# A change to a kernel

A Trainium2 kernel in Tile. Each change is traced through the code before it is run; then its result is given, and at the end why.

## The inputs

From the reference program:

~~~python
kernel_name = 'mk_adaln_ffn_d2_seqx_r8_82e8f0'
~~~

The reference program's inputs, by name, type and shape:

~~~text
x: float32 [8, 128, 512]
itok_B_0_7: int32 [8]
itok_B_3_7: int32 [8]
L0_cond_W: float32 [512, 512]
L0_cond_Wr: float32 [8, 512]
L0_cond_A: float32 [8, 16, 512]
L0_cond_B: float32 [8, 512, 16]
L0_ffn_qweight_gu: uint32 [64, 2752]
L0_ffn_qzeros_gu: uint32 [4, 344]
L0_ffn_scales_gu: float32 [4, 2752]
L0_ffn_g_idx_gu: int32 [512]
L0_ffn_qweight_down: uint32 [172, 512]
L0_ffn_qzeros_down: uint32 [10, 64]
L0_ffn_scales_down: float32 [10, 512]
L0_ffn_g_idx_down: int32 [1376]
L1_cond_weight: float32 [8, 512, 512]
L1_ffn_ln_w: float32 [512]
L1_ffn_gate_w: float32 [1792, 512]
L1_ffn_up_w: float32 [1792, 512]
L1_ffn_down_w: float32 [512, 1792]
~~~

## The kernel

This version passes the check below.

~~~python
from contextlib import ExitStack
import numpy as np
import concourse.bacc as bacc
import concourse.bass as bass
import concourse.tile as tile
from concourse import mybir
from concourse._compat import with_exitstack
from concourse.bass_utils import run_bass_kernel_spmd
from concourse.masks import make_identity
F32 = mybir.dt.float32
F32R = mybir.dt.float32r
I32 = mybir.dt.int32
U32 = mybir.dt.uint32
AF = mybir.ActivationFunctionType
ALU = mybir.AluOpType
P = 128
B, T, D = 8, 128, 512
NT = B * T
TB = 512
NTB = NT // TB
KC = D // P
E, R = 8, 16
LANG_BIAS = 5.0
SCALING = 2.0
RMS_EPS = 1e-5
INTER0 = 1376
NW = INTER0 // 8
NREM = NW - P
NREMF = 8 * NREM
NJ0 = 11
CH0 = [P] * 10 + [NREMF - 2 * P]
GROUPS0 = [(0, 4), (4, 8), (8, 11)]
NG_GU = 4
NG_D = 10
INTER1 = 1792
NJ1 = INTER1 // P
BLOCKS1 = [(0, 4), (4, 8), (8, 11), (11, 14)]
EPS = 2.0**-12
HSCALE = 1.0 - 2.0**-13
def rem_pieces(jj, width):
    at = 0
    while at < width:
        s, r = divmod(P * jj + at, NREM)
        n = min(NREM - r, width - at)
        yield s, r, r + n, at
        at += n
@with_exitstack
def adaln_ffn_kernel(ctx: ExitStack, tc: tile.TileContext, a, out):
    nc = tc.nc
    const = ctx.enter_context(tc.tile_pool(name="const", bufs=1, side="left"))
    work = ctx.enter_context(tc.tile_pool(name="work", bufs=3, side="left"))
    psum = ctx.enter_context(tc.tile_pool(name="psum", bufs=8, space=bass.MemoryType.PSUM))
    def bank(name):
        return psum.tile([P, 512], F32, tag="ps", name=name)
    xT = const.tile([P, KC, NT], F32, name="xT")
    aT = const.tile([P, KC, NT], F32, name="aT")
    gu_stack, wd_stack, cond_stack = ExitStack(), ExitStack(), ExitStack()
    gup = gu_stack.enter_context(tc.tile_pool(name="gup", bufs=1, side="left"))
    wdp = wd_stack.enter_context(tc.tile_pool(name="wdp", bufs=1, side="right"))
    cp = cond_stack.enter_context(tc.tile_pool(name="cond", bufs=1, side="right"))
    def split(x, hld, scaled=False):
        hi, lo, di = hld
        nc.scalar.activation(hi, x, AF.Copy, scale=HSCALE)
        low = x if scaled else lo.bitcast(F32)
        nc.gpsimd.tensor_tensor(x if scaled else lo, x, hi.bitcast(F32), ALU.subtract)
        if scaled:
            nc.scalar.activation(lo, x, AF.Copy, scale=1.0 / EPS)
        nc.vector.scalar_tensor_tensor(di, low, -1.0 / EPS, hi.bitcast(F32), ALU.mult, ALU.add)
    def products(banks, pairs):
        b0, b1 = banks
        n = len(pairs)
        for i, (w, r) in enumerate(pairs):
            nc.tensor.matmul(b0, lhsT=w[0], rhs=r[0], start=(i == 0), stop=False)
        for i, (w, r) in enumerate(pairs):
            nc.tensor.matmul(b1, lhsT=w[2], rhs=r[2], start=(i == 0), stop=(i == n - 1))
        for i, (w, r) in enumerate(pairs):
            nc.tensor.matmul(b0, lhsT=w[1], rhs=r[1], start=False, stop=(i == n - 1))
    def joined(out, banks, tmp, add=None):
        nc.scalar.activation(tmp, banks[1], AF.Copy, scale=-EPS)
        if add is not None:
            nc.gpsimd.tensor_tensor(tmp, tmp, add, ALU.add)
        nc.vector.scalar_tensor_tensor(out, banks[0], 1.0 + EPS, tmp, ALU.mult, ALU.add)
    g_idx = const.tile([P, KC + NJ0], I32, name="g_idx")
    nc.sync.dma_start(out=g_idx[:, :KC], in_=a["g_idx_gu"])
    nc.sync.dma_start(out=g_idx[:, KC:], in_=a["g_idx_d"])
    ids = const.tile([P, 2, B], I32, name="ids")
    nc.sync.dma_start(out=ids[:, 0, :], in_=a["ids0"].partition_broadcast(P))
    nc.sync.dma_start(out=ids[:, 1, :], in_=a["ids1"].partition_broadcast(P))
    wrT = cp.tile([P, KC, E], F32, name="wrT")
    nc.sync.dma_start(out=wrT, in_=a["WrT"])
    xsrc = a["xT"].rearrange("(c p) t -> p c t", p=P)
    aTw = cp.tile([P, KC, E * R], F32, name="aTw")
    wT = cp.tile([P, KC, D], F32, name="wT")
    bT = cp.tile([P, D], F32, name="bT")
    for c in range(KC):
        (nc.sync, nc.scalar)[c % 2].dma_start(out=xT[:, c, :], in_=xsrc[:, c, :])
    nc.scalar.dma_start(out=aTw, in_=a["AT"])
    nc.scalar.dma_start(out=wT, in_=a["WT"])
    nc.scalar.dma_start(out=bT, in_=a["BT"])
    qw = gup.tile([P, 2 * INTER0], U32, name="qw")
    nc.sync.dma_start(out=qw[0:64, :], in_=a["qw_gu"])
    nc.scalar.dma_start(out=qw[64:128, :], in_=a["qw_gu"])
    qwd = wdp.tile([P, D], U32, name="qwd")
    nc.sync.dma_start(out=qwd, in_=a["qw_d"][0:P, :])
    qwdr = wdp.tile([P, 3, D], U32, name="qwdr")
    nc.sync.dma_start(
        out=qwdr[:, 0:2, :], in_=a["qw_d_rem"][0 : 2 * P, :].rearrange("(j p) o -> p j o", p=P)
    )
    nc.sync.dma_start(out=qwdr[: CH0[10], 2, :], in_=a["qw_d_rem"][2 * P :, :])
    shr = wdp.tile([P, 3], U32, name="shr")
    nc.sync.dma_start(out=shr, in_=a["rem_shifts"])
    ln_w = const.tile([P, KC], F32, name="ln_w")
    nc.sync.dma_start(out=ln_w, in_=a["ln_w"])
    iota_p = const.tile([P, 1], I32, name="iota_p")
    nc.gpsimd.iota(iota_p, pattern=[[0, 1]], base=0, channel_multiplier=1)
    iota_e = const.tile([P, E], I32, name="iota_e")
    nc.gpsimd.iota(iota_e, pattern=[[1, E]], base=0, channel_multiplier=0)
    ident = const.tile([P, P], F32, name="ident")
    make_identity(nc, ident)
    eps = const.tile([P, 1], F32, name="eps")
    nc.gpsimd.memset(eps, RMS_EPS)
    def in_range(dst, src, n, name):
        wrap = const.tile(list(src.shape), F32, name=f"wrap_{name}")
        nc.vector.tensor_scalar(wrap, src, 0.0, float(n), ALU.is_lt, ALU.mult)
        nc.vector.tensor_tensor(wrap, wrap, src, ALU.add)
        nc.vector.tensor_scalar(dst, wrap, 0.0, float(n - 1), ALU.max, ALU.min)
    idx = const.tile([P, KC + NJ0], I32, name="idx")
    in_range(idx[:, :KC], g_idx[:, :KC], NG_GU, "gu")
    in_range(idx[:, KC:], g_idx[:, KC:], NG_D, "d")
    lora = const.tile([P, B], F32, name="lora")
    in_range(lora, ids[:, 1, :], E, "l1")
    row1 = const.tile([P, B], I32, name="row1")
    nc.vector.scalar_tensor_tensor(
        row1, lora, float(P), iota_p.to_broadcast([P, B]), ALU.mult, ALU.add
    )
    def gather(dst, table, at, n=P):
        nc.gpsimd.indirect_dma_start(
            out=dst,
            out_offset=None,
            in_=table,
            in_offset=bass.IndirectOffsetOnAxis(ap=at[:n, :], axis=0),
        )
    sg, qz = {}, gup.tile([P, KC, 2 * NW], U32, name="qz")
    def gather_scales(g):
        j0, j1 = GROUPS0[g]
        n = 2 * sum(CH0[j0:j1])
        sg[g] = gup.tile([P, KC, 1024], F32, tag="sg", bufs=2, name=f"sg{g}")
        for c in range(KC):
            gather(sg[g][:, c, :n], a[f"sc_gu{g}"], idx[:, c : c + 1])
    for c in range(KC):
        gather(qz[:, c, :], a["qz_gu"], idx[:, c : c + 1])
    gather_scales(0)
    gather_scales(1)
    wd = wdp.tile([P, NJ0, D], F32, name="wd")
    qzd = wdp.tile([P, NJ0, D // 8], U32, name="qzd")
    for k in range(NJ0):
        gather(qzd[: CH0[k], k, :], a["qz_d"], idx[:, KC + k : KC + k + 1], CH0[k])
        gather(wd[: CH0[k], k, :], a["sc_d"], idx[:, KC + k : KC + k + 1], CH0[k])
    pl = bank("logits")
    for b in range(B):
        for c in range(KC):
            nc.tensor.matmul(
                pl[:, b * E : (b + 1) * E],
                lhsT=xT[:, c, b * T : (b + 1) * T],
                rhs=wrT[:, c, :],
                start=(c == 0),
                stop=(c == KC - 1),
            )
    ebc = iota_e[:, None, :].to_broadcast([P, B, E])
    logits = cp.tile([P, B, E], F32, name="logits_sb")
    nc.vector.tensor_tensor(
        logits, ids[:, 0, :, None].to_broadcast([P, B, E]), ebc, ALU.is_equal
    )
    nc.vector.scalar_tensor_tensor(
        logits.rearrange("p b e -> p (b e)"),
        logits.rearrange("p b e -> p (b e)"),
        LANG_BIAS,
        pl[:, : B * E],
        ALU.mult,
        ALU.add,
    )
    top = cp.tile([P, B, 8], F32, name="top")
    topi = cp.tile([P, B, 8], U32, name="topi")
    for b in range(B):
        nc.vector.max(top[:, b, :], logits[:, b, :])
        nc.vector.max_index(topi[:, b, :], top[:, b, :], logits[:, b, :])
    w = cp.tile([P, 2, B, 1], F32, name="w")
    dif = cp.tile([P, B, 1], F32, name="dif")
    ex = cp.tile([P, B, 1], F32, name="ex")
    nc.vector.tensor_tensor(dif, top[:, :, 1:2], top[:, :, 0:1], ALU.subtract)
    nc.scalar.activation(ex, dif, AF.Exp)
    nc.vector.tensor_scalar(dif, ex, 1.0, None, ALU.add)
    nc.vector.reciprocal(dif, dif)
    nc.vector.tensor_scalar(w[:, 0], dif, SCALING, None, ALU.mult)
    nc.vector.tensor_tensor(w[:, 1], w[:, 0], ex, ALU.mult)
    gates = cp.tile([P, B, E], F32, name="gates")
    second = cp.tile([P, B, E], F32, name="second")
    for n, g in enumerate((gates, second)):
        nc.vector.tensor_tensor(g, topi[:, :, n : n + 1].to_broadcast([P, B, E]), ebc, ALU.is_equal)
        nc.vector.tensor_tensor(g, g, w[:, n].to_broadcast([P, B, E]), ALU.mult)
    nc.vector.tensor_tensor(gates, gates, second, ALU.add)
    gx = cp.tile([P, B * E, R], F32, name="gx")
    nc.vector.tensor_copy(
        gx, gates.rearrange("p b e -> p (b e)")[:, :, None].to_broadcast([P, B * E, R])
    )
    for tb in range(NTB):
        cols = slice(tb * TB, (tb + 1) * TB)
        ph = bank("h")
        for c in range(KC):
            nc.tensor.matmul(
                ph, lhsT=aTw[:, c, :], rhs=xT[:, c, cols], start=(c == 0), stop=(c == KC - 1)
            )
        base = []
        for m in range(KC):
            pb = bank("base")
            base.append(pb)
            for c in range(KC):
                nc.tensor.matmul(
                    pb, lhsT=wT[:, c, m * P : (m + 1) * P], rhs=xT[:, c, cols], start=(c == 0), stop=False
                )
        pg = bank("gT")
        for i in range(TB // T):
            b = tb * (TB // T) + i
            nc.tensor.transpose(
                pg[:, i * T : (i + 1) * T],
                gx[:, b * E : (b + 1) * E, :].rearrange("p e r -> p (e r)"),
                ident,
            )
        gT = cp.tile([P, TB], F32, tag="gT", bufs=2, name="gT_sb")
        nc.scalar.copy(gT, pg)
        hg = cp.tile([P, TB], F32, tag="hg", bufs=2, name="hg")
        nc.vector.tensor_tensor(hg, gT, ph, ALU.mult)
        for m in range(KC):
            nc.tensor.matmul(
                base[m], lhsT=bT[:, m * P : (m + 1) * P], rhs=hg, start=False, stop=True
            )
            nc.scalar.copy(aT[:, m, cols], base[m])
    cond_stack.close()
    nc.vector.tensor_scalar(qw[64:128, :], qw[64:128, :], 4, None, ALU.logical_shift_right)
    def nibble(dst, src, s):
        nc.vector.tensor_scalar(dst, src, 4 * s, 15, ALU.logical_shift_right, ALU.bitwise_and)
    def gate_up_weights(j):
        n = CH0[j]
        at = 2 * P * j
        wq = gup.tile([P, KC, 2 * n], U32, tag="wq", bufs=2, name="wq")
        zq = gup.tile([P, KC, 2 * n], U32, tag="zq", bufs=2, name="zq")
        wf = gup.tile([P, KC, 2 * n], F32, tag="wf", bufs=3, name="wf")
        for c in range(KC):
            nibble(wq[:, c, :], qw[:, at : at + 2 * n], 2 * c)
        if j < 8:
            nibble(zq, qz[:, :, : 2 * P], j)
        else:
            zv = zq.rearrange("p c (h n) -> p c h n", h=2)
            rem = qz[:, :, 2 * P :].rearrange("p c (h r) -> p c h r", h=2)
            for s, r0, r1, col in rem_pieces(j - 8, n):
                nibble(zv[:, :, :, col : col + r1 - r0], rem[:, :, :, r0:r1], s)
        nc.vector.scalar_tensor_tensor(wf, wq, 1.0, zq, ALU.subtract, ALU.subtract)
        g = next(i for i, (j0, j1) in enumerate(GROUPS0) if j0 <= j < j1)
        off = 2 * P * (j - GROUPS0[g][0])
        nc.vector.tensor_tensor(wf, wf, sg[g][:, :, off : off + 2 * n], ALU.mult)
        return wf
    def down_weights(k0, k1):
        n = CH0[k0]
        nk = k1 - k0
        wq = gup.tile([P, nk, D], U32, tag="wq", bufs=2, name="wqd")
        zq = gup.tile([P, nk, D], U32, tag="zq", bufs=2, name="zqd")
        t = gup.tile([P, nk, D], F32, tag="td", name="td")
        for k in range(k0, k1):
            if k < 8:
                nibble(wq[:, k - k0, :], qwd, k)
            else:
                nc.vector.tensor_tensor(
                    wq[:n, k - k0, :],
                    qwdr[:n, k - 8, :],
                    shr[:n, k - 8 : k - 7].to_broadcast([n, D]),
                    ALU.logical_shift_right,
                )
        if k0 >= 8:
            nc.vector.tensor_scalar(wq[:n], wq[:n], 15, None, ALU.bitwise_and)
        zv = zq.rearrange("p k (o s) -> p k o s", s=8)
        for s in range(8):
            nibble(zv[:n, :, :, s], qzd[:n, k0:k1, :], s)
        nc.vector.scalar_tensor_tensor(t[:n], wq[:n], 1.0, zq[:n], ALU.subtract, ALU.subtract)
        nc.vector.tensor_tensor(wd[:n, k0:k1, :], t[:n], wd[:n, k0:k1, :], ALU.mult)
    hp = wd_stack.enter_context(tc.tile_pool(name="h0", bufs=1, side="right"))
    h0 = hp.tile([P, NJ0, NT], F32, name="h0")
    def gate_up(wt, n, rhs, dst):
        for tb in range(NTB):
            cols = slice(tb * TB, (tb + 1) * TB)
            pg, pu = bank("gate"), bank("up")
            for half, ps in enumerate((pg, pu)):
                for c in range(KC):
                    nc.tensor.matmul(
                        ps[:n, :],
                        lhsT=wt[:, c, half * n : (half + 1) * n],
                        rhs=rhs[:, c, cols],
                        start=(c == 0),
                        stop=(c == KC - 1),
                    )
            s = work.tile([P, TB], F32, tag="t0", bufs=2, name="silu")
            nc.scalar.activation(s[:n, :], pg[:n, :], AF.Silu)
            nc.vector.tensor_tensor(dst[:n, cols], s[:n, :], pu[:n, :], ALU.mult)
    AHEAD = 2
    ready = {j: gate_up_weights(j) for j in range(AHEAD)}
    down_blocks = [(0, 2), (2, 4), (4, 6), (6, 8), (8, 10), (10, 11)]
    for j in range(NJ0):
        if j + AHEAD < NJ0:
            if j + AHEAD == GROUPS0[1][0]:
                gather_scales(2)
            ready[j + AHEAD] = gate_up_weights(j + AHEAD)
        gate_up(ready.pop(j), CH0[j], aT, h0[:, j, :])
        if 3 <= j < 3 + len(down_blocks):
            down_weights(*down_blocks[j - 3])
    gu_stack.close()
    l1 = ctx.enter_context(tc.tile_pool(name="l1", bufs=1, side="left"))
    ad_stack = ExitStack()
    ad = ad_stack.enter_context(tc.tile_pool(name="ad", bufs=1, side="left"))
    w1s, wgus = {}, {}
    def load_w1(b):
        w1s[b] = ad.tile([P, KC * D], F32, tag="w1", bufs=3, name="w1")
        gather(w1s[b], a["w1"], row1[:, b : b + 1])
    def load_wgu(j):
        wgus[j] = l1.tile([P, KC, 2 * P], F32, tag="wgu", bufs=2, name="wgu")
        nc.sync.dma_start(out=wgus[j], in_=a["wgu1"][j])
    for b in range(3):
        load_w1(b)
    nx3 = [l1.tile([P, KC, NT], F32R, name=f"nx{i}") for i in range(3)]
    for j in range(2):
        load_wgu(j)
    for tb in range(NTB):
        cols = slice(tb * TB, (tb + 1) * TB)
        for m in range(KC):
            ps = bank("down0")
            for k in range(NJ0):
                nc.tensor.matmul(
                    ps,
                    lhsT=wd[: CH0[k], k, m * P : (m + 1) * P],
                    rhs=h0[: CH0[k], k, cols],
                    start=(k == 0),
                    stop=(k == NJ0 - 1),
                )
            nc.vector.tensor_tensor(xT[:, m, cols], xT[:, m, cols], ps, ALU.add)
    wd_stack.close()
    f1 = ctx.enter_context(tc.tile_pool(name="f1", bufs=1, side="right"))
    def adapt(b):
        ps = bank("adapt")
        wt = w1s.pop(b)
        for c in range(KC):
            nc.tensor.matmul(
                ps,
                lhsT=xT[:, c, b * T : (b + 1) * T],
                rhs=wt[:, c * D : (c + 1) * D],
                start=(c == 0),
                stop=(c == KC - 1),
            )
        sq = ad.tile([P, D], F32, tag="sq", bufs=2, name="sq")
        ss = ad.tile([P, 1], F32, tag="ss", bufs=3, name="ss")
        nc.scalar.activation(sq, ps, AF.Square, accum_out=ss)
        nc.scalar.activation(ss, ss, AF.Sqrt, bias=eps, scale=1.0 / D)
        nc.vector.reciprocal(ss, ss)
        nx = ad.tile([P, D], F32, tag="nx", bufs=2, name="nx")
        nc.vector.tensor_scalar(nx, ps, ss, None, ALU.mult)
        return nx
    def normed(b, nx):
        pt = bank("nxT")
        for c in range(KC):
            nc.tensor.transpose(pt[:, c * T : (c + 1) * T], nx[:, c * P : (c + 1) * P], ident)
        nc.vector.tensor_tensor(
            aT[:, :, b * T : (b + 1) * T],
            pt.rearrange("p (c t) -> p c t", c=KC),
            ln_w[:, :, None].to_broadcast([P, KC, T]),
            ALU.mult,
        )
        at = slice(b * T, (b + 1) * T)
        split(aT[:, :, at], [x[:, :, at] for x in nx3], scaled=True)
    prev = None
    for b in range(B):
        nx = adapt(b)
        if b + 3 < B:
            load_w1(b + 3)
        if prev is not None:
            normed(b - 1, prev)
        prev = nx
    normed(B - 1, prev)
    ad_stack.close()
    fh = ctx.enter_context(tc.tile_pool(name="fh", bufs=1, side="left"))
    w3, d3, h3 = {}, {}, {}
    def prepare(j):
        w3[j] = [f1.tile([P, KC, 2 * P], F32R, tag=f"w{i}", bufs=2, name=f"w{i}") for i in range(3)]
        split(wgus.pop(j), w3[j])
        if j + 2 < NJ1:
            load_wgu(j + 2)
    def prepare_down(j):
        raw = f1.tile([P, D], F32, tag="wd", bufs=2, name="wd1")
        nc.sync.dma_start(out=raw, in_=a["wd1"][:, j, :])
        d3[j] = [f1.tile([P, D], F32R, tag=f"d{i}", bufs=4, name=f"d{i}") for i in range(3)]
        split(raw, d3[j], scaled=True)
    def gate_up3(j, tb):
        cols = slice(tb * TB, (tb + 1) * TB)
        banks = [(bank(f"{n}"), bank(f"{n}d")) for n in ("gate", "up")]
        got = []
        for half in range(2):
            products(
                banks[half],
                [
                    ([w[:, c, half * P : (half + 1) * P] for w in w3[j]], [x[:, c, cols] for x in nx3])
                    for c in range(KC)
                ],
            )
            t = work.tile([P, TB], F32, tag=f"t{half}", bufs=2, name=f"t{half}")
            joined(t, banks[half], t)
            got.append(t)
        nc.scalar.activation(got[0], got[0], AF.Silu)
        nc.vector.tensor_tensor(got[1], got[0], got[1], ALU.mult)
        h3[j, tb] = [fh.tile([P, TB], F32R, tag=f"h{i}", bufs=9, name=f"h{i}") for i in range(3)]
        split(got[1], h3[j, tb])
    prepare(0)
    prepare(1)
    for j0, j1 in BLOCKS1:
        for j in range(j0, j1):
            prepare_down(j)
            for tb in range(NTB):
                gate_up3(j, tb)
            if j + 2 < NJ1:
                prepare(j + 2)
        for tb in range(NTB):
            cols = slice(tb * TB, (tb + 1) * TB)
            for m in range(KC):
                banks = bank("down1"), bank("down1d")
                products(
                    banks,
                    [([w[:, m * P : (m + 1) * P] for w in d3[j]], h3[j, tb]) for j in range(j0, j1)],
                )
                tmp = work.tile([P, TB], F32, tag="t0", bufs=2, name="dt")
                if j1 < NJ1:
                    joined(xT[:, m, cols], banks, tmp, add=xT[:, m, cols])
                else:
                    joined(tmp, banks, tmp, add=xT[:, m, cols])
                    nc.sync.dma_start(out=out[m * P : (m + 1) * P, cols], in_=tmp)
def hidden_order(w, axis):
    w = np.moveaxis(np.asarray(w), axis, 0)
    rest = w.shape[1:]
    w = w.reshape(64, 4, 2, *rest)
    w = np.moveaxis(w, 0, 2).reshape(D, *rest)
    return np.moveaxis(w, 0, axis)
def inner_order(w, axis):
    w = np.moveaxis(np.asarray(w), axis, 0)
    rest = w.shape[1:]
    w = np.moveaxis(w.reshape(NW, 8, *rest), 1, 0)
    main = w[:, :P].reshape(8 * P, *rest)
    rem = w[:, P:].reshape(NREMF, *rest)
    return np.moveaxis(np.concatenate([main, rem]), 0, axis)
def gate_up_order(w):
    n = w.shape[0]
    gate, up = (inner_order(h, 1) for h in (w[:, :INTER0], w[:, INTER0:]))
    cols = []
    for j, width in enumerate(CH0):
        cols += [gate[:, P * j : P * j + width], up[:, P * j : P * j + width]]
    return np.concatenate(cols, axis=1).reshape(n, 2 * INTER0)
def chunks(w):
    return w.reshape(-1, P, w.shape[1]).transpose(1, 0, 2)
def laid_out(i):
    sc = gate_up_order(i["L0_ffn_scales_gu"])
    qz = i["L0_ffn_qzeros_gu"].reshape(NG_GU, 2, NW)
    g_d = np.concatenate([inner_order(i["L0_ffn_g_idx_down"], 0), np.zeros(P - CH0[10], np.int32)])
    rem = np.minimum(np.arange(3 * P), NREMF - 1)
    gate, up = (i[k].reshape(NJ1, P, KC, P).transpose(0, 3, 2, 1) for k in ("L1_ffn_gate_w", "L1_ffn_up_w"))
    d = {
        "xT": i["x"].reshape(NT, D).T,
        "ids0": i["itok_B_0_7"],
        "ids1": i["itok_B_3_7"],
        "WT": chunks(hidden_order(i["L0_cond_W"], 0).T),
        "WrT": chunks(i["L0_cond_Wr"].T),
        "AT": chunks(i["L0_cond_A"].reshape(E * R, D).T),
        "BT": hidden_order(i["L0_cond_B"], 1).transpose(0, 2, 1).reshape(E * R, D),
        "qw_gu": gate_up_order(i["L0_ffn_qweight_gu"]),
        "qz_gu": np.concatenate([qz[:, :, :P].reshape(NG_GU, -1), qz[:, :, P:].reshape(NG_GU, -1)], axis=1),
        "g_idx_gu": hidden_order(i["L0_ffn_g_idx_gu"], 0).reshape(KC, P).T,
        "qw_d": i["L0_ffn_qweight_down"],
        "qw_d_rem": np.tile(i["L0_ffn_qweight_down"][P:], (8, 1)),
        "rem_shifts": (4 * (rem // NREM)).astype(np.uint32).reshape(3, P).T,
        "qz_d": i["L0_ffn_qzeros_down"],
        "sc_d": i["L0_ffn_scales_down"],
        "g_idx_d": g_d.reshape(NJ0, P).T,
        "w1": i["L1_cond_weight"].transpose(0, 2, 1).reshape(E, KC, P, D).transpose(0, 2, 1, 3).reshape(E * P, KC * D),
        "ln_w": i["L1_ffn_ln_w"].reshape(KC, P).T,
        "wgu1": np.stack([gate, up], axis=3).reshape(NJ1, P, KC, 2 * P),
        "wd1": chunks(i["L1_ffn_down_w"].T),
    }
    for g, (j0, j1) in enumerate(GROUPS0):
        d[f"sc_gu{g}"] = sc[:, 2 * P * j0 : 2 * P * j0 + 2 * sum(CH0[j0:j1])]
    return {k: np.ascontiguousarray(v) for k, v in d.items()}
def kernel(**inputs):
    laid = laid_out({k: np.asarray(v) for k, v in inputs.items()})
    nc = bacc.Bacc("TRN2", target_bir_lowering=False, num_devices=1)
    arrays, aps = {}, {}
    for name, v in laid.items():
        arrays[f"in_{name}"] = v
        aps[name] = nc.dram_tensor(
            f"in_{name}", v.shape, mybir.dt.from_np(v.dtype), kind="ExternalInput"
        ).ap()
    out = nc.dram_tensor("out_0", (D, NT), F32, kind="ExternalOutput").ap()
    with tile.TileContext(nc) as tc:
        adaln_ffn_kernel(tc, aps, out)
    r = run_bass_kernel_spmd(nc, [arrays], core_ids=[0])
    got = np.asarray(r.results[0]["out_0"])
    return np.ascontiguousarray(got.reshape(D, B, T).transpose(1, 2, 0))
~~~

## The check

Each version is built for the chip and then run in the instruction-level simulator with its race detector on. The run must end, and the outputs must be finite and agree with the reference within bounds. A version can fail by a data race, a semaphore race, a deadlock, NaN or inf, wrong values, a read of memory that it has not written, or a refusal by the build. The simulator fills memory that was never written with NaN and refuses most reads of bytes that still belong to an earlier tile. Tile gives a tile its slot at its first write; tiles of one tag take their slots in the order in which the code first writes them, while other ready work may be reordered; a deadlock over slots is found when the kernel is built.

## Change 1, to the kernel above

~~~diff
--- before.py
+++ after.py
@@ -11,6 +11,8 @@
 F32R = mybir.dt.float32r
 I32 = mybir.dt.int32
 U32 = mybir.dt.uint32
+U16 = mybir.dt.uint16
+BF16 = mybir.dt.bfloat16
 AF = mybir.ActivationFunctionType
 ALU = mybir.AluOpType
 P = 128
@@ -29,7 +31,7 @@
 NREMF = 8 * NREM
 NJ0 = 11
 CH0 = [P] * 10 + [NREMF - 2 * P]
-GROUPS0 = [(0, 4), (4, 8), (8, 11)]
+GROUPS0 = [(0, 2), (2, 4), (4, 6), (6, 8), (8, 10), (10, 11)]
 NG_GU = 4
 NG_D = 10
 INTER1 = 1792
@@ -53,28 +55,31 @@
     def bank(name):
         return psum.tile([P, 512], F32, tag="ps", name=name)
     xT = const.tile([P, KC, NT], F32, name="xT")
-    aT = const.tile([P, KC, NT], F32, name="aT")
+    a3 = [const.tile([P, KC, NT], F32R, name=f"a{i}") for i in range(3)]
     gu_stack, wd_stack, cond_stack = ExitStack(), ExitStack(), ExitStack()
     gup = gu_stack.enter_context(tc.tile_pool(name="gup", bufs=1, side="left"))
     wdp = wd_stack.enter_context(tc.tile_pool(name="wdp", bufs=1, side="right"))
     cp = cond_stack.enter_context(tc.tile_pool(name="cond", bufs=1, side="right"))
-    def split(x, hld, scaled=False):
+    def split(x, hld, scaled=False, low_on=None):
         hi, lo, di = hld
         nc.scalar.activation(hi, x, AF.Copy, scale=HSCALE)
-        low = x if scaled else lo.bitcast(F32)
-        nc.gpsimd.tensor_tensor(x if scaled else lo, x, hi.bitcast(F32), ALU.subtract)
+        low = x if scaled else lo
+        (low_on or nc.vector).tensor_tensor(low, x, hi.bitcast(F32), ALU.subtract)
         if scaled:
             nc.scalar.activation(lo, x, AF.Copy, scale=1.0 / EPS)
+        else:
+            low = lo.bitcast(F32)
         nc.vector.scalar_tensor_tensor(di, low, -1.0 / EPS, hi.bitcast(F32), ALU.mult, ALU.add)
     def products(banks, pairs):
         b0, b1 = banks
         n = len(pairs)
         for i, (w, r) in enumerate(pairs):
-            nc.tensor.matmul(b0, lhsT=w[0], rhs=r[0], start=(i == 0), stop=False)
-        for i, (w, r) in enumerate(pairs):
             nc.tensor.matmul(b1, lhsT=w[2], rhs=r[2], start=(i == 0), stop=(i == n - 1))
-        for i, (w, r) in enumerate(pairs):
-            nc.tensor.matmul(b0, lhsT=w[1], rhs=r[1], start=False, stop=(i == n - 1))
+        for h in range(2):
+            for i, (w, r) in enumerate(pairs):
+                nc.tensor.matmul(
+                    b0, lhsT=w[h], rhs=r[h], start=(h == 0 and i == 0), stop=(h == 1 and i == n - 1)
+                )
     def joined(out, banks, tmp, add=None):
         nc.scalar.activation(tmp, banks[1], AF.Copy, scale=-EPS)
         if add is not None:
@@ -97,17 +102,26 @@
     nc.scalar.dma_start(out=aTw, in_=a["AT"])
     nc.scalar.dma_start(out=wT, in_=a["WT"])
     nc.scalar.dma_start(out=bT, in_=a["BT"])
-    qw = gup.tile([P, 2 * INTER0], U32, name="qw")
-    nc.sync.dma_start(out=qw[0:64, :], in_=a["qw_gu"])
-    nc.scalar.dma_start(out=qw[64:128, :], in_=a["qw_gu"])
-    qwd = wdp.tile([P, D], U32, name="qwd")
-    nc.sync.dma_start(out=qwd, in_=a["qw_d"][0:P, :])
-    qwdr = wdp.tile([P, 3, D], U32, name="qwdr")
+    qws = {}
+    def load_qw(g):
+        j0, j1 = GROUPS0[g]
+        n = 2 * sum(CH0[j0:j1])
+        qws[g] = gup.tile([P, 2, 4 * P], U16, tag="qw", bufs=2, name="qw")
+        for half in range(2):
+            nc.sync.dma_start(
+                out=qws[g][64 * half : 64 * half + 64, :, :n],
+                in_=a["qw_gu"][:, :, 2 * P * j0 : 2 * P * j0 + n],
+            )
+    load_qw(0)
+    load_qw(1)
+    qwd = gup.tile([P, 2, D], U16, name="qwd")
+    nc.sync.dma_start(out=qwd, in_=a["qw_d"])
+    qwdr = gup.tile([P, 3, D], U16, name="qwdr")
     nc.sync.dma_start(
         out=qwdr[:, 0:2, :], in_=a["qw_d_rem"][0 : 2 * P, :].rearrange("(j p) o -> p j o", p=P)
     )
     nc.sync.dma_start(out=qwdr[: CH0[10], 2, :], in_=a["qw_d_rem"][2 * P :, :])
-    shr = wdp.tile([P, 3], U32, name="shr")
+    shr = gup.tile([P, 3], U16, name="shr")
     nc.sync.dma_start(out=shr, in_=a["rem_shifts"])
     ln_w = const.tile([P, KC], F32, name="ln_w")
     nc.sync.dma_start(out=ln_w, in_=a["ln_w"])
@@ -140,19 +154,19 @@
             in_=table,
             in_offset=bass.IndirectOffsetOnAxis(ap=at[:n, :], axis=0),
         )
-    sg, qz = {}, gup.tile([P, KC, 2 * NW], U32, name="qz")
+    sg, qz = {}, gup.tile([P, KC, 2, 2 * NW], U16, name="qz")
     def gather_scales(g):
         j0, j1 = GROUPS0[g]
         n = 2 * sum(CH0[j0:j1])
-        sg[g] = gup.tile([P, KC, 1024], F32, tag="sg", bufs=2, name=f"sg{g}")
+        sg[g] = gup.tile([P, KC, 4 * P], F32, tag="sg", bufs=2, name="sg")
         for c in range(KC):
             gather(sg[g][:, c, :n], a[f"sc_gu{g}"], idx[:, c : c + 1])
     for c in range(KC):
-        gather(qz[:, c, :], a["qz_gu"], idx[:, c : c + 1])
+        gather(qz[:, c].rearrange("p h n -> p (h n)"), a["qz_gu"], idx[:, c : c + 1])
     gather_scales(0)
     gather_scales(1)
     wd = wdp.tile([P, NJ0, D], F32, name="wd")
-    qzd = wdp.tile([P, NJ0, D // 8], U32, name="qzd")
+    qzd = gup.tile([P, NJ0, P], U16, name="qzd")
     for k in range(NJ0):
         gather(qzd[: CH0[k], k, :], a["qz_d"], idx[:, KC + k : KC + k + 1], CH0[k])
         gather(wd[: CH0[k], k, :], a["sc_d"], idx[:, KC + k : KC + k + 1], CH0[k])
@@ -234,40 +248,62 @@
             nc.tensor.matmul(
                 base[m], lhsT=bT[:, m * P : (m + 1) * P], rhs=hg, start=False, stop=True
             )
-            nc.scalar.copy(aT[:, m, cols], base[m])
+            hi, lo, di = (x[:, m, cols] for x in a3)
+            low = work.tile([P, TB], F32, tag="t0", bufs=2, name="low")
+            nc.scalar.activation(hi, base[m], AF.Copy, scale=HSCALE)
+            nc.vector.tensor_tensor(low, base[m], hi.bitcast(F32), ALU.subtract)
+            nc.scalar.activation(lo, low, AF.Copy, scale=1.0 / EPS)
+            nc.vector.scalar_tensor_tensor(di, low, -1.0 / EPS, hi.bitcast(F32), ALU.mult, ALU.add)
     cond_stack.close()
-    nc.vector.tensor_scalar(qw[64:128, :], qw[64:128, :], 4, None, ALU.logical_shift_right)
     def nibble(dst, src, s):
         nc.vector.tensor_scalar(dst, src, 4 * s, 15, ALU.logical_shift_right, ALU.bitwise_and)
+    def quant(shape):
+        return [
+            gup.tile(shape, dt, tag=name, bufs=1, name=name)
+            for name, dt in (("wq", U16), ("zq", U16), ("dq", BF16))
+        ]
+    w3 = {}
+    def split_weights(pool, bufs, raw, j, n, low_on=None):
+        w3[j] = []
+        for half in range(2):
+            t = [pool.tile([P, KC, P], F32R, tag=f"w{i}", bufs=bufs, name=f"w{i}") for i in range(3)]
+            t = [x[:, :, :n] for x in t]
+            split(raw[:, :, half * n : (half + 1) * n], t, low_on=low_on)
+            w3[j].append(t)
     def gate_up_weights(j):
         n = CH0[j]
-        at = 2 * P * j
-        wq = gup.tile([P, KC, 2 * n], U32, tag="wq", bufs=2, name="wq")
-        zq = gup.tile([P, KC, 2 * n], U32, tag="zq", bufs=2, name="zq")
-        wf = gup.tile([P, KC, 2 * n], F32, tag="wf", bufs=3, name="wf")
-        for c in range(KC):
-            nibble(wq[:, c, :], qw[:, at : at + 2 * n], 2 * c)
+        g = next(i for i, (j0, j1) in enumerate(GROUPS0) if j0 <= j < j1)
+        off = 2 * P * (j - GROUPS0[g][0])
+        if off == 0:
+            nc.vector.tensor_scalar(
+                qws[g][64:128], qws[g][64:128], 4, None, ALU.logical_shift_right
+            )
+        wq, zq, dq = quant([P, KC, 2 * n])
+        for odd in range(2):
+            nibble(wq[:, odd::2, :], qws[g][:, :, off : off + 2 * n], 2 * odd)
         if j < 8:
-            nibble(zq, qz[:, :, : 2 * P], j)
+            nibble(zq, qz[:, :, j // 4, : 2 * P], j % 4)
         else:
             zv = zq.rearrange("p c (h n) -> p c h n", h=2)
-            rem = qz[:, :, 2 * P :].rearrange("p c (h r) -> p c h r", h=2)
             for s, r0, r1, col in rem_pieces(j - 8, n):
-                nibble(zv[:, :, :, col : col + r1 - r0], rem[:, :, :, r0:r1], s)
-        nc.vector.scalar_tensor_tensor(wf, wq, 1.0, zq, ALU.subtract, ALU.subtract)
-        g = next(i for i, (j0, j1) in enumerate(GROUPS0) if j0 <= j < j1)
-        off = 2 * P * (j - GROUPS0[g][0])
-        nc.vector.tensor_tensor(wf, wf, sg[g][:, :, off : off + 2 * n], ALU.mult)
-        return wf
+                rem = qz[:, :, s // 4, 2 * P :].rearrange("p c (h r) -> p c h r", h=2)
+                nibble(zv[:, :, :, col : col + r1 - r0], rem[:, :, :, r0:r1], s % 4)
+        nc.vector.tensor_tensor(dq, wq, zq, ALU.subtract)
+        wf = gup.tile([P, KC, 2 * n], F32, tag="wf", bufs=1, name="wf")
+        nc.vector.scalar_tensor_tensor(
+            wf, dq, 1.0, sg[g][:, :, off : off + 2 * n], ALU.subtract, ALU.mult
+        )
+        split_weights(gup, 3, wf, j, n)
+        if j + 1 == GROUPS0[g][1] and g + 2 < len(GROUPS0):
+            load_qw(g + 2)
+            gather_scales(g + 2)
     def down_weights(k0, k1):
         n = CH0[k0]
         nk = k1 - k0
-        wq = gup.tile([P, nk, D], U32, tag="wq", bufs=2, name="wqd")
-        zq = gup.tile([P, nk, D], U32, tag="zq", bufs=2, name="zqd")
-        t = gup.tile([P, nk, D], F32, tag="td", name="td")
+        wq, zq, dq = quant([P, nk, D])
         for k in range(k0, k1):
             if k < 8:
-                nibble(wq[:, k - k0, :], qwd, k)
+                nibble(wq[:, k - k0, :], qwd[:, k // 4, :], k % 4)
             else:
                 nc.vector.tensor_tensor(
                     wq[:n, k - k0, :],
@@ -277,38 +313,39 @@
                 )
         if k0 >= 8:
             nc.vector.tensor_scalar(wq[:n], wq[:n], 15, None, ALU.bitwise_and)
-        zv = zq.rearrange("p k (o s) -> p k o s", s=8)
-        for s in range(8):
-            nibble(zv[:n, :, :, s], qzd[:n, k0:k1, :], s)
-        nc.vector.scalar_tensor_tensor(t[:n], wq[:n], 1.0, zq[:n], ALU.subtract, ALU.subtract)
-        nc.vector.tensor_tensor(wd[:n, k0:k1, :], t[:n], wd[:n, k0:k1, :], ALU.mult)
+        for r in range(4):
+            nibble(zq[:n, :, r * P : (r + 1) * P], qzd[:n, k0:k1, :], r)
+        nc.vector.tensor_tensor(dq[:n], wq[:n], zq[:n], ALU.subtract)
+        nc.vector.scalar_tensor_tensor(
+            wd[:n, k0:k1, :], dq[:n], 1.0, wd[:n, k0:k1, :], ALU.subtract, ALU.mult
+        )
     hp = wd_stack.enter_context(tc.tile_pool(name="h0", bufs=1, side="right"))
     h0 = hp.tile([P, NJ0, NT], F32, name="h0")
-    def gate_up(wt, n, rhs, dst):
-        for tb in range(NTB):
-            cols = slice(tb * TB, (tb + 1) * TB)
-            pg, pu = bank("gate"), bank("up")
-            for half, ps in enumerate((pg, pu)):
-                for c in range(KC):
-                    nc.tensor.matmul(
-                        ps[:n, :],
-                        lhsT=wt[:, c, half * n : (half + 1) * n],
-                        rhs=rhs[:, c, cols],
-                        start=(c == 0),
-                        stop=(c == KC - 1),
-                    )
-            s = work.tile([P, TB], F32, tag="t0", bufs=2, name="silu")
-            nc.scalar.activation(s[:n, :], pg[:n, :], AF.Silu)
-            nc.vector.tensor_tensor(dst[:n, cols], s[:n, :], pu[:n, :], ALU.mult)
-    AHEAD = 2
-    ready = {j: gate_up_weights(j) for j in range(AHEAD)}
+    def gate_up(j, tb, n, out):
+        cols = slice(tb * TB, (tb + 1) * TB)
+        got = []
+        for half, name in enumerate(("gate", "up")):
+            banks = bank(name), bank(f"{name}d")
+            w = w3[j][half]
+            products(
+                [x[:n] for x in banks], [([x[:, c] for x in w], [x[:, c, cols] for x in a3]) for c in range(KC)]
+            )
+            t = work.tile([P, TB], F32, tag=f"t{half}", bufs=2, name=f"t{half}")[:n]
+            joined(t, [x[:n] for x in banks], t)
+            got.append(t)
+        nc.scalar.activation(got[0], got[0], AF.Silu)
+        out = got[1] if out is None else out
+        nc.vector.tensor_tensor(out, got[0], got[1], ALU.mult)
+        return out
+    AHEAD = 1
+    for j in range(AHEAD):
+        gate_up_weights(j)
     down_blocks = [(0, 2), (2, 4), (4, 6), (6, 8), (8, 10), (10, 11)]
     for j in range(NJ0):
         if j + AHEAD < NJ0:
-            if j + AHEAD == GROUPS0[1][0]:
-                gather_scales(2)
-            ready[j + AHEAD] = gate_up_weights(j + AHEAD)
-        gate_up(ready.pop(j), CH0[j], aT, h0[:, j, :])
+            gate_up_weights(j + AHEAD)
+        for tb in range(NTB):
+            gate_up(j, tb, CH0[j], h0[: CH0[j], j, tb * TB : (tb + 1) * TB])
         if 3 <= j < 3 + len(down_blocks):
             down_weights(*down_blocks[j - 3])
     gu_stack.close()
@@ -324,9 +361,14 @@
         nc.sync.dma_start(out=wgus[j], in_=a["wgu1"][j])
     for b in range(3):
         load_w1(b)
-    nx3 = [l1.tile([P, KC, NT], F32R, name=f"nx{i}") for i in range(3)]
     for j in range(2):
         load_wgu(j)
+    def prepare(j):
+        split_weights(l1, 4, wgus.pop(j), j, P, nc.gpsimd)
+        if j + 2 < NJ1:
+            load_wgu(j + 2)
+    prepare(0)
+    prepare(1)
     for tb in range(NTB):
         cols = slice(tb * TB, (tb + 1) * TB)
         for m in range(KC):
@@ -353,26 +395,26 @@
                 start=(c == 0),
                 stop=(c == KC - 1),
             )
-        sq = ad.tile([P, D], F32, tag="sq", bufs=2, name="sq")
+        sq = work.tile([P, D], F32, tag="t0", bufs=2, name="sq")
         ss = ad.tile([P, 1], F32, tag="ss", bufs=3, name="ss")
         nc.scalar.activation(sq, ps, AF.Square, accum_out=ss)
         nc.scalar.activation(ss, ss, AF.Sqrt, bias=eps, scale=1.0 / D)
         nc.vector.reciprocal(ss, ss)
-        nx = ad.tile([P, D], F32, tag="nx", bufs=2, name="nx")
+        nx = work.tile([P, D], F32, tag="t1", bufs=2, name="nx")
         nc.vector.tensor_scalar(nx, ps, ss, None, ALU.mult)
         return nx
     def normed(b, nx):
         pt = bank("nxT")
         for c in range(KC):
             nc.tensor.transpose(pt[:, c * T : (c + 1) * T], nx[:, c * P : (c + 1) * P], ident)
+        raw = ad.tile([P, KC, T], F32, tag="raw", bufs=2, name="raw")
         nc.vector.tensor_tensor(
-            aT[:, :, b * T : (b + 1) * T],
+            raw,
             pt.rearrange("p (c t) -> p c t", c=KC),
             ln_w[:, :, None].to_broadcast([P, KC, T]),
             ALU.mult,
         )
-        at = slice(b * T, (b + 1) * T)
-        split(aT[:, :, at], [x[:, :, at] for x in nx3], scaled=True)
+        split(raw, [x[:, :, b * T : (b + 1) * T] for x in a3], scaled=True)
     prev = None
     for b in range(B):
         nx = adapt(b)
@@ -384,38 +426,16 @@
     normed(B - 1, prev)
     ad_stack.close()
     fh = ctx.enter_context(tc.tile_pool(name="fh", bufs=1, side="left"))
-    w3, d3, h3 = {}, {}, {}
-    def prepare(j):
-        w3[j] = [f1.tile([P, KC, 2 * P], F32R, tag=f"w{i}", bufs=2, name=f"w{i}") for i in range(3)]
-        split(wgus.pop(j), w3[j])
-        if j + 2 < NJ1:
-            load_wgu(j + 2)
+    d3, h3 = {}, {}
     def prepare_down(j):
         raw = f1.tile([P, D], F32, tag="wd", bufs=2, name="wd1")
         nc.sync.dma_start(out=raw, in_=a["wd1"][:, j, :])
         d3[j] = [f1.tile([P, D], F32R, tag=f"d{i}", bufs=4, name=f"d{i}") for i in range(3)]
-        split(raw, d3[j], scaled=True)
+        split(raw, d3[j], scaled=True, low_on=nc.gpsimd)
     def gate_up3(j, tb):
-        cols = slice(tb * TB, (tb + 1) * TB)
-        banks = [(bank(f"{n}"), bank(f"{n}d")) for n in ("gate", "up")]
-        got = []
-        for half in range(2):
-            products(
-                banks[half],
-                [
-                    ([w[:, c, half * P : (half + 1) * P] for w in w3[j]], [x[:, c, cols] for x in nx3])
-                    for c in range(KC)
-                ],
-            )
-            t = work.tile([P, TB], F32, tag=f"t{half}", bufs=2, name=f"t{half}")
-            joined(t, banks[half], t)
-            got.append(t)
-        nc.scalar.activation(got[0], got[0], AF.Silu)
-        nc.vector.tensor_tensor(got[1], got[0], got[1], ALU.mult)
+        h = gate_up(j, tb, P, None)
         h3[j, tb] = [fh.tile([P, TB], F32R, tag=f"h{i}", bufs=9, name=f"h{i}") for i in range(3)]
-        split(got[1], h3[j, tb])
-    prepare(0)
-    prepare(1)
+        split(h, h3[j, tb])
     for j0, j1 in BLOCKS1:
         for j in range(j0, j1):
             prepare_down(j)
@@ -443,6 +463,16 @@
     w = w.reshape(64, 4, 2, *rest)
     w = np.moveaxis(w, 0, 2).reshape(D, *rest)
     return np.moveaxis(w, 0, axis)
+def x_order(w, axis):
+    w = np.moveaxis(np.asarray(w), axis, 0)
+    rest = w.shape[1:]
+    w = np.moveaxis(w.reshape(64, 2, 4, *rest), (2, 1), (0, 1)).reshape(D, *rest)
+    return np.moveaxis(w, 0, axis)
+def x_order_undone(w):
+    return np.moveaxis(w.reshape(4, 2, 64, -1), (0, 1), (2, 1)).reshape(D, -1)
+def pairs(w):
+    w = np.ascontiguousarray(w).astype("<u4").view("<u2")
+    return w.reshape(w.shape[0], -1, 2).transpose(0, 2, 1)
 def inner_order(w, axis):
     w = np.moveaxis(np.asarray(w), axis, 0)
     rest = w.shape[1:]
@@ -463,29 +493,32 @@
     sc = gate_up_order(i["L0_ffn_scales_gu"])
     qz = i["L0_ffn_qzeros_gu"].reshape(NG_GU, 2, NW)
     g_d = np.concatenate([inner_order(i["L0_ffn_g_idx_down"], 0), np.zeros(P - CH0[10], np.int32)])
-    rem = np.minimum(np.arange(3 * P), NREMF - 1)
+    nib = np.minimum(np.arange(3 * P), NREMF - 1) // NREM
+    qd = pairs(x_order(i["L0_ffn_qweight_down"], 1))
     gate, up = (i[k].reshape(NJ1, P, KC, P).transpose(0, 3, 2, 1) for k in ("L1_ffn_gate_w", "L1_ffn_up_w"))
     d = {
-        "xT": i["x"].reshape(NT, D).T,
+        "xT": x_order(i["x"].reshape(NT, D), 1).T,
         "ids0": i["itok_B_0_7"],
         "ids1": i["itok_B_3_7"],
-        "WT": chunks(hidden_order(i["L0_cond_W"], 0).T),
-        "WrT": chunks(i["L0_cond_Wr"].T),
-        "AT": chunks(i["L0_cond_A"].reshape(E * R, D).T),
+        "WT": chunks(x_order(hidden_order(i["L0_cond_W"], 0), 1).T),
+        "WrT": chunks(x_order(i["L0_cond_Wr"], 1).T),
+        "AT": chunks(x_order(i["L0_cond_A"].reshape(E * R, D), 1).T),
         "BT": hidden_order(i["L0_cond_B"], 1).transpose(0, 2, 1).reshape(E * R, D),
-        "qw_gu": gate_up_order(i["L0_ffn_qweight_gu"]),
-        "qz_gu": np.concatenate([qz[:, :, :P].reshape(NG_GU, -1), qz[:, :, P:].reshape(NG_GU, -1)], axis=1),
+        "qw_gu": pairs(gate_up_order(i["L0_ffn_qweight_gu"])),
+        "qz_gu": pairs(
+            np.concatenate([qz[:, :, :P].reshape(NG_GU, -1), qz[:, :, P:].reshape(NG_GU, -1)], axis=1)
+        ).reshape(NG_GU, -1),
         "g_idx_gu": hidden_order(i["L0_ffn_g_idx_gu"], 0).reshape(KC, P).T,
-        "qw_d": i["L0_ffn_qweight_down"],
-        "qw_d_rem": np.tile(i["L0_ffn_qweight_down"][P:], (8, 1)),
-        "rem_shifts": (4 * (rem // NREM)).astype(np.uint32).reshape(3, P).T,
-        "qz_d": i["L0_ffn_qzeros_down"],
-        "sc_d": i["L0_ffn_scales_down"],
+        "qw_d": qd[:P],
+        "qw_d_rem": np.concatenate([qd[P:, s // 4] for s in range(8)]),
+        "rem_shifts": (4 * (nib % 4)).astype(np.uint16).reshape(3, P).T,
+        "qz_d": pairs(i["L0_ffn_qzeros_down"]).reshape(NG_D, P),
+        "sc_d": x_order(i["L0_ffn_scales_down"], 1),
         "g_idx_d": g_d.reshape(NJ0, P).T,
-        "w1": i["L1_cond_weight"].transpose(0, 2, 1).reshape(E, KC, P, D).transpose(0, 2, 1, 3).reshape(E * P, KC * D),
+        "w1": x_order(i["L1_cond_weight"], 2).transpose(0, 2, 1).reshape(E, KC, P, D).transpose(0, 2, 1, 3).reshape(E * P, KC * D),
         "ln_w": i["L1_ffn_ln_w"].reshape(KC, P).T,
         "wgu1": np.stack([gate, up], axis=3).reshape(NJ1, P, KC, 2 * P),
-        "wd1": chunks(i["L1_ffn_down_w"].T),
+        "wd1": chunks(x_order(i["L1_ffn_down_w"], 0).T),
     }
     for g, (j0, j1) in enumerate(GROUPS0):
         d[f"sc_gu{g}"] = sc[:, 2 * P * j0 : 2 * P * j0 + 2 * sum(CH0[j0:j1])]
@@ -504,4 +537,4 @@
         adaln_ffn_kernel(tc, aps, out)
     r = run_bass_kernel_spmd(nc, [arrays], core_ids=[0])
     got = np.asarray(r.results[0]["out_0"])
-    return np.ascontiguousarray(got.reshape(D, B, T).transpose(1, 2, 0))
+    return np.ascontiguousarray(x_order_undone(got).reshape(D, B, T).transpose(1, 2, 0))
~~~

### Trace

1. Hunks in order.
- `U16`, `BF16` added; `GROUPS0` becomes six groups: (0,2) … (8,10), (10,11).
- `aT` replaced by three F32R tiles `a3` in `const`.
- `split` gains `low_on` (VectorE by default); `products` issues `b1` first.
- `qw` becomes per-group tiles `qws[g]`, [P, 2, 512] U16, tag "qw", bufs=2, loaded `[..., :n]`. `qwd`, `qwdr`, `shr`, `qzd` become U16 and move to `gup`; `qz` is [P, KC, 2, 344] U16; "sg" shrinks to 512 columns.
- The conditioning output is split from `base[m]` into `a3`, with `low` in tag "t0".
- The one shift of `qw[64:128, :]` is removed; a shift per group appears in `gate_up_weights`.
- `quant` (tags wq, zq, dq, bufs=1), `wf` bufs=1, `split_weights` (tags w0..w2).
- `down_weights` reads U16 halves; `gate_up` uses four banks; `AHEAD = 1`.
- `prepare` moves before `down0`, into `l1`, bufs=4; `sq`, `nx` move to "t0", "t1"; `raw` added in `ad`.
- Host: `x_order`, `pairs`, `x_order_undone`.

2. The `qws` load. Constants: NW = 172, NREM = 44, NREMF = 352, `CH0[10]` = 352 − 256 = 96. `load_qw` has `n = 2 * sum(CH0[j0:j1])` and writes `qws[g][64 * half : 64 * half + 64, :, :n]`.
- g = 0: n = 512, the whole row of `4 * P` = 512 columns.
- g = 2, g = 4: n = 512, whole again.
- g = 5, (10, 11): n = 192. Source columns 2560..2752, and 2·INTER0 = 2752, so in bounds. Only columns 0..191 of each of the two rows are written; columns 192..511 are not.

3. The shift. `if off == 0:` runs `tensor_scalar(qws[g][64:128], qws[g][64:128], 4, None, ALU.logical_shift_right)`. The operand has no `:n`, so it reads [64, 2, 512]. `off` is 0 at j = 0, 2, 4, 6, 8, 10. For g = 0..4 every byte read was written by the two DMAs of step 2. For j = 10, g = 5, does any instruction write columns 192..511 under the name `qws[5]`? The only writers are `load_qw(5)`, cut at `:n`, and the shift itself.

4. Whose bytes are those? Tag "qw" has two slots. `load_qw(0)` and `load_qw(1)` take both. `load_qw(g + 2)` is issued when `j + 1 == GROUPS0[g][1]`: j = 1 loads g = 2, j = 3 loads g = 3, j = 5 loads g = 4, j = 7 loads g = 5 (3 + 2 = 5 < 6); j = 9 gives 6 < 6, false. Five tiles precede `qws[5]` in two slots, each written in full, so the slot it receives holds an earlier tile's data; by the alternation that is `qws[3]`, free after its last read at j = 7. The shift at `gate_up_weights(10)`, issued in loop trip j = 9, reads 2 × 320 U16 elements per partition on partitions 64..127 that still belong to that earlier tile. The simulator refuses such a read. The values would never reach an output, since `nibble` reads `off : off + 2 * n` = 0..192, but the read itself is the fault and no schedule avoids it.

5. The same question for `sg[5]`. The gather writes `[:, c, :n]`, 192 columns; the reader takes `sg[g][:, :, off : off + 2 * n]` with n = 96, off = 0, the same 192 columns. Closed by that slice. For `qzd`, `qwdr`, `wd` at k = 10, writes cover `[: CH0[k]]` and `down_weights(10, 11)` reads `[:n]`, 96 partitions.

6. Could the build stop earlier on space? KiB per partition. `const`: `xT` 16, `a3` 48, small tiles about 1.5. `work`: t0 and t1, 2 × 2 each, 8. `gup`: qw 4, `qwd` 2, `qwdr` 3, `qz` 5.4 (4·2·344·2 = 5504 bytes), sg 2 × 8 = 16, `qzd` 2.75, wq/zq/dq 6, `wf` 4, w0..w2 3 × 3 × 2 = 18; about 61.5. Left about 135. Right: `wd` 22 plus `h0` 44 = 66 (`cp`, about 23, is closed before `hp` opens). Total about 201. The Trainium skill, page "SBUF — State Buffer", gives about 208 KiB usable per partition, which leaves about 7.
Second phase, `wdp` and `h0` still open: 73.5 + `l1` (wgu 8, w tags 3 × 4 × 2 = 24) + `ad` (w1 24, raw 4, ss small) = 133.6, plus 66, about 200. Last phase: 73.5 + 32 + `fh` 54 + `f1` (4 + 24) = 187.5. All three fit.

7. Slots for w0..w2 in `gup`, bufs=3, two tiles per j. j = 0 takes two slots, j = 1 half 0 the third. j = 1 half 1 needs the slot of j = 0 half 0, released after `gate_up(0, 1, ...)`, which is written later in the code. Is there a cycle? Those matmuls need `a3`, `w3[0]`, banks, and for bank reuse `joined` of j = 0. `joined` needs t0/t1 tiles, whose earlier users (`low`) are finished. None of these needs `w3[1]`, and ready work may be reordered ahead of the blocked split. `wf` (bufs=1) for j = 2 waits on that split, which waits only on j = 0. `quant` tiles of `down_weights` at j = 3 follow those of `gate_up_weights(4)`, released once `wf` for 4 is written; that needs the split for 3, which needs `gate_up(2)`. The chain always points to a smaller j, so there is no cycle. In `l1`, four slots hold `prepare(0)` and `prepare(1)`; `prepare(j + 2)` follows `gate_up3(j, ...)`.

8. PSUM and operands. `split` of `base[m]`: `tensor_tensor(low, base[m], hi.bitcast(F32), ...)` has one PSUM input, within the limit of one that the Trainium skill, page "PSUM — Partial Sum Buffer", sets for VectorE. ScalarE and VectorE both read that bank, and the VectorE read depends on `hi`, so they are ordered. `products` gives each bank one `start=True`, on its first matmul. `low_on=nc.gpsimd` is used only with SBUF operands (`wgus`, `raw`). The shift's input and output both start at partition 64. Whether the builder accepts U16 shifts, a BF16 `dq` or a VectorE write into an F32R `lo`, the Trainium skill does not say; `wq − zq` lies in −15..15, exact in BF16.

9. Index mapping. `wq[:, odd::2, :]` pairs c = odd + 2h with half h and nibble `2 * odd`: global nibble 4h + 2·odd = 2c, plus one on partitions 64..127 through the shift, matching `hidden_order`. `x_order` places column o·8 + h·4 + r at r·128 + h·64 + o, and `zq[:n, :, r * P : (r + 1) * P]` takes nibble r of `qzd` column h·64 + o: they agree. `x_order_undone` inverts it. For `nx` in t1, bufs=2: `nx(b)` needs the slot of `nx(b − 2)`, released by `normed(b - 2)`, written earlier.

10. Weighing. Space fits by about 7 KiB, no slot cycle was found, and the mappings agree. A build refusal over the new dtypes is possible but not shown by any printed line. The unsliced shift of `qws[5][64:128]` reads columns 192..511 that `load_qw(5)` never writes, in a reused slot, on every schedule. The forecast is a refused read of bytes still belonging to an earlier "qw" tile, at `gate_up_weights(10)`.

Verdict before the run: it reads memory that it has not written, or goes out of bounds (chance of passing: 5 in 100).

### Result

The version read memory that it had not written, or went out of bounds.

~~~text
RuntimeError: Attempt to read data for sbuf tensor qw_1122 (id: 178) accessed memory that's potentially conflicting with
  - qw_683 (line 109, id: 109)
~~~

## Trying a fix

Steps 3 and 4 found this fault: `qw_1122` (id 178) is the reading tile, `qws[5]`; `qw_683` (id 109) is the earlier "qw" tile, likely `qws[3]`. The shift must stop at the group's loaded width, which covers both chunks of a two-chunk group.

~~~diff
--- before.py
+++ after.py
@@ -276,7 +276,7 @@
         off = 2 * P * (j - GROUPS0[g][0])
         if off == 0:
-            nc.vector.tensor_scalar(
-                qws[g][64:128], qws[g][64:128], 4, None, ALU.logical_shift_right
-            )
+            width = 2 * sum(CH0[slice(*GROUPS0[g])])
+            upper = qws[g][64:128, :, :width]
+            nc.vector.tensor_scalar(upper, upper, 4, None, ALU.logical_shift_right)
         wq, zq, dq = quant([P, KC, 2 * n])
         for odd in range(2):
~~~

The width is 512 for groups 0 to 4 and 192 for group 5, exactly what `load_qw` writes, so no unwritten column is read and the second chunk of each pair is still shifted. No tile, slot or space total changes. The remaining risk is a fault that the first one hid in the later phases or in the new index mappings and roundings; the mappings recount correctly, so passing is likely. Chance of passing: 87 in 100.

The patched version passed the check.

The run confirms that cutting the shift to the loaded width removes the refused read and that no further fault stood behind it in the check; the patched version was not run on a chip. It does not show which group `qw_683` held. The unwritten columns are no longer read. By the code no output depended on them, so the patch satisfies the check and mends nothing that would have changed a result on a chip. It adds no order and gives up nothing of the change. Allocating the "qw" tile at width `n` in `load_qw` is another place to mend.

## Why change 1 failed

The rule is the simulator's refusal to read bytes that still belong to an earlier tile. The kernel before the change also shifted `qw[64:128, :]` whole, but its two DMAs filled all `2 * INTER0` columns first.

By the code only the checker objects: the shift is elementwise, stays inside the tile's own slot, and `nibble` reads only columns 0..191 of `qws[5]`.

The trace in hindsight. Steps 2 to 4 decided it. Three counts are off. Step 6 gives "`cp`, about 23"; `aTw` 2, `wT` 8, `bT` 2, `gx` 4, `gT` 4, `hg` 4 and 1.5 of small tiles make 25.5 KiB. No total used it. Step 6 also gives the small tiles of `const` as "about 1.5"; with `ident` at 512 bytes and the others at 32 or 64 each, they make about 1 KiB, so its totals are about half a KiB high and the space still fits. The items it lists for `gup` add up to about 61.2 KiB, not 61.5. Step 4's "by the alternation that is `qws[3]`" is an inference that the message does not confirm. The run reached the simulator, so the build accepted the space, the slots of step 7 and the U16, BF16 and F32R operands left open in step 8. The patched version changes only the shift, and its pass supports the mappings of step 9. The trace named no second fault, and none showed.

To carry over. When one full-width tile is replaced by fixed-size per-group tiles that rotate through slots and are loaded with `:n`, compute n for the shortest group and check that every reader, in-place operations included, is cut to that width, or that the rest of the tile is written before it is read.
